# A change to a kernel

A Trainium2 kernel in Tile. Each change is traced through the code before it is run; then its result is given, and at the end why.

## The inputs

From the reference program:

~~~python
kernel_name = 'mk_gnn_resnorm_d1_gnn_r8_2c994b'
~~~

The reference program's inputs, by name, type and shape:

~~~text
x: float32 [6250, 64]
src: int32 [206250]
dst: int32 [206250]
edge_attr_64: float32 [206250, 64]
L0_gnn_u: float32 [1, 16]
L0_gnn_W1a: float32 [128, 128]
L0_gnn_b1a: float32 [128]
L0_gnn_W1b: float32 [64, 128]
L0_gnn_b1b: float32 [64]
L0_gnn_W2a: float32 [128, 128]
L0_gnn_b2a: float32 [128]
L0_gnn_W2b: float32 [64, 128]
L0_gnn_b2b: float32 [64]
L0_gnn_Wr: float32 [64, 128]
L0_gnn_br: float32 [64]
~~~

## The kernel

This version passes the check below. Parts that the changes do not touch are left out, as marked.

~~~python
from contextlib import ExitStack
import concourse.bass as bass
import concourse.tile as tile
from concourse import mybir
from concourse._compat import with_exitstack
from concourse.masks import make_identity
F32 = mybir.dt.float32
BF16 = mybir.dt.bfloat16
I32 = mybir.dt.int32
U16 = mybir.dt.uint16
AF = mybir.ActivationFunctionType
ALU = mybir.AluOpType
PSUM = bass.MemoryType.PSUM
DRAM = bass.MemoryType.DRAM
P = 128
EPS = 1e-5
GRP = 52
SUB = 4
RUNS = 4
RED = 8
@with_exitstack
def general_path(
# ... lines 23 to 39 left out
):
    nc = tc.nc
    N, D = x.shape
    H = w1aT.shape[1]
    E = src.shape[0]
    NT = E // P
    NB = N // P + 1
    assert E % P == 0 and N % P != 0 and 2 * D == P and H == P
    NS = -(-(NT + NB) // (RUNS * RED)) * RUNS * RED
    RUN = NS // RUNS
    NPAD = NS - NT
    W = D + 2
    const = ctx.enter_context(tc.tile_pool(name="const", bufs=1))
    dram = ctx.enter_context(tc.tile_pool(name="dram", bufs=1, space=DRAM))
    rows = dram.tile([P * NS, W], F32, name="rows")
    sums = dram.tile([P * NS, D + 1], F32, name="sums")
    by_edge = ctx.enter_context(ExitStack())
    ep = by_edge.enter_context(tc.tile_pool(name="edge", bufs=1))
    src_i = ep.tile([P, NT], I32, name="src_i")
    nc.sync.dma_start(src_i, src.rearrange("(p t) -> p t", p=P))
    dst_i = ep.tile([P, NT], I32, name="dst_i")
    nc.scalar.dma_start(dst_i, dst.rearrange("(p t) -> p t", p=P))
    ident = const.tile([P, P], F32, name="ident")
    make_identity(nc, ident)
    iota_i = const.tile([P, P], I32, name="iota_i")
    nc.gpsimd.iota(iota_i, pattern=[[1, P]], base=0, channel_multiplier=0)
    iota = const.tile([P, P], F32, name="iota")
    nc.vector.tensor_copy(iota, iota_i)
    diff_i = const.tile([P, P], I32, name="diff_i")
    nc.gpsimd.iota(diff_i, pattern=[[1, P]], base=0, channel_multiplier=-1)
    before = const.tile([P, P], F32, name="before")
    nc.vector.tensor_scalar(before, diff_i, 0.0, None, op0=ALU.is_gt)
    ones = const.tile([P, P], F32, name="ones")
    nc.vector.memset(ones, 1.0)
    part_i = const.tile([P, 1], I32, name="part_i")
    nc.gpsimd.iota(part_i, pattern=[[0, 1]], base=0, channel_multiplier=NS)
    q = ep.tile([P, NPAD], F32, name="q")
    nc.gpsimd.iota(q, pattern=[[P, NPAD]], base=0, channel_multiplier=1, allow_small_or_imprecise_dtypes=True)
    t_f = ep.tile([P, NS], F32, name="t_f")
    nc.gpsimd.iota(t_f, pattern=[[1, NS]], base=0, channel_multiplier=0, allow_small_or_imprecise_dtypes=True)
    padrow = const.tile([P, W], F32, name="padrow")
    nc.vector.memset(padrow, 0.0)
    nc.vector.memset(padrow[:, D + 1 : D + 2], -1.0)
    eps = const.tile([P, 1], F32, name="eps")
    nc.vector.memset(eps, EPS)
    def load(ap, name):
        t = const.tile(list(ap.shape), F32, name=name)
        nc.scalar.dma_start(t, ap)
        return t
    def column(ap, name):
        t = const.tile([ap.shape[0], 1], F32, name=name)
        nc.scalar.dma_start(t, ap.rearrange("(p o) -> p o", o=1))
        return t
    def row(ap, name):
        t = const.tile([P, ap.shape[0]], F32, name=name)
        nc.scalar.dma_start(t, bass.AP(tensor=ap.tensor, offset=ap.offset, ap=[[0, P], [1, ap.shape[0]]]))
        return t
# ... lines 97 to 102 left out
    ahead = 2
    assert NT % GRP == 0 and GRP % SUB == 0
    mp = by_edge.enter_context(tc.tile_pool(name="msg", bufs=ahead + 1))
    edge_v = edge.rearrange("(p t) f -> p t f", p=P)
    msgs = {}
    def loads(g):
        msg = mp.tile([P, GRP, 2 * D], F32, name="msg")
        msgs[g] = msg
        nc.sync.dma_start(msg[:, :, D:], edge_v[:, g * GRP : (g + 1) * GRP, :])
        for k in range(GRP):
            t = g * GRP + k
            nc.gpsimd.indirect_dma_start(
                out=msg[:, k, :D],
                out_offset=None,
                in_=x,
                in_offset=bass.IndirectOffsetOnAxis(ap=dst_i[:, t : t + 1], axis=0),
            )
    for g in range(min(ahead, ngrp)):
        loads(g)
    hi = ep.tile([P, NT], BF16, name="hi")
    aux = ep.tile([P, NT, 2], F32, name="aux")
    rowidx = ep.tile([P, NT], I32, name="rowidx")
    padidx = ep.tile([P, NPAD], I32, name="padidx")
    keep = const.tile([P, NS], F32, name="keep")
    lastidx = const.tile([P, NB], I32, name="lastidx")
    cross = const.tile([P, RUNS - 1, NB], F32, name="cross")
    running = [const.tile([P, NB], F32, name=f"running{i}") for i in range(2)]
    def to_rows(idx, slot_i, n, pool):
        a = pool.tile([P, n], I32, name="slot_lo")
        nc.vector.tensor_scalar(a, slot_i, P - 1, None, op0=ALU.bitwise_and)
        b = pool.tile([P, n], I32, name="slot_hi")
        nc.vector.tensor_scalar(b, slot_i, 7, None, op0=ALU.arith_shift_right)
        nc.vector.scalar_tensor_tensor(idx, a, float(NS), b, op0=ALU.mult, op1=ALU.add)
    with tc.tile_pool(name="sort", bufs=1) as sp, tc.tile_pool(name="sort_ps", bufs=1, space=PSUM) as spp:
        tmp_i = sp.tile([P, NT], I32, name="tmp_i")
        nc.vector.tensor_scalar(tmp_i, src_i, 7, None, op0=ALU.arith_shift_right)
        nc.vector.tensor_copy(hi, tmp_i)
        lo_i = sp.tile([P, NT], I32, name="lo_i")
# ... lines 141 to 143 left out
        cnt = sp.tile([P, NB], F32, name="cnt")
        mask0 = sp.tile([P, NT], BF16, name="mask0")
# ... lines 146 to 149 left out
        ps = spp.tile([P, 2, NB], F32, name="cnt_ps")
        nc.tensor.matmul(ps[:, 0, :], before, cnt, start=True, stop=True)
        nc.tensor.matmul(ps[:, 1, :], ones, cnt, start=True, stop=True)
        total = sp.tile([P, NB], F32, name="total")
        nc.vector.tensor_copy(total, ps[:, 1, :])
        tiles_i = sp.tile([P, NB], I32, name="tiles_i")
        nc.vector.tensor_scalar(tiles_i, total, 1.0, float(P - 1), op0=ALU.max, op1=ALU.add)
        tiles_s = sp.tile([P, NB], I32, name="tiles_s")
        nc.vector.tensor_scalar(tiles_s, tiles_i, 7, None, op0=ALU.arith_shift_right)
        tiles = sp.tile([P, NB], F32, name="tiles")
        nc.vector.tensor_copy(tiles, tiles_s)
        ends = sp.tile([P, NB], F32, name="ends")
        nc.vector.tensor_tensor_scan(ends, ones[:, :NB], tiles, 0.0, op0=ALU.mult, op1=ALU.add)
        starts = sp.tile([P, NB], F32, name="starts")
# ... lines 164 to 166 left out
        last = sp.tile([P, NB], F32, name="last")
        nc.vector.tensor_scalar(last, ends, -1.0, None, op0=ALU.add)
        part_f = sp.tile([P, 1], F32, name="part_f")
        nc.vector.tensor_copy(part_f, part_i)
        nc.vector.tensor_scalar(lastidx, last, part_f, None, op0=ALU.add)
        pads = sp.tile([P, NB], F32, name="pads")
        nc.vector.scalar_tensor_tensor(pads, tiles, float(P), total, op0=ALU.mult, op1=ALU.subtract)
        padend = sp.tile([P, NB], F32, name="padend")
        nc.vector.tensor_tensor_scan(padend, ones[:, :NB], pads, 0.0, op0=ALU.mult, op1=ALU.add)
        padstart = sp.tile([P, NB], F32, name="padstart")
        nc.vector.tensor_sub(padstart, padend, pads)
        pslot = sp.tile([P, NPAD], F32, name="pslot")
        nc.vector.tensor_copy(pslot, q)
        pedge = sp.tile([P, NPAD], F32, name="pedge")
# ... lines 181 to 185 left out
        pslot_i = sp.tile([P, NPAD], I32, name="pslot_i")
# ... lines 187 to 200 left out
    CH = min(8, ngrp)
    with (
        tc.tile_pool(name="slot", bufs=2) as slp,
        tc.tile_pool(name="slot1", bufs=1) as slp1,
        tc.tile_pool(name="orow", bufs=2) as op,
        tc.tile_pool(name="ew", bufs=3) as ew,
        tc.tile_pool(name="eps", bufs=2, space=PSUM) as eps_p,
    ):
        one16 = slp1.tile([P, CH * GRP], U16, name="one16")
        nc.vector.memset(one16, 1)
        state = {"i": 0}
        def slots(c0, c1):
            n = c1 - c0
            was, now = running[state["i"]], running[1 - state["i"]]
            state["i"] = 1 - state["i"]
            slot = slp1.tile([P, n], F32, name="slot", padded_shape=[P, CH * GRP])
            for b in range(NB):
                mask = slp.tile([P, n], U16, name="mask", padded_shape=[P, CH * GRP])
                nc.vector.tensor_scalar(mask, hi[:, c0:c1], float(b), None, op0=ALU.is_equal)
                scan = slp.tile([P, n], F32, name="scan", padded_shape=[P, CH * GRP])
                nc.vector.tensor_tensor_scan(
                    scan, one16[:, :n], mask, was[:, b : b + 1], op0=ALU.mult, op1=ALU.add
                )
                if b == 0:
                    nc.vector.tensor_copy(slot, scan)
                else:
                    nc.vector.copy_predicated(slot, mask, scan)
                if c1 < NT:
                    nc.scalar.copy(now[:, b : b + 1], scan[:, n - 1 : n])
            slot_i = slp1.tile([P, n], I32, name="slot_i", padded_shape=[P, CH * GRP])
            nc.vector.tensor_copy(slot_i, slot)
            to_rows(rowidx[:, c0:c1], slot_i, n, slp1)
        def scatter(idx, data):
            s = nc.gpsimd.indirect_dma_start(
                out=rows,
                out_offset=bass.IndirectOffsetOnAxis(ap=idx, axis=0),
                in_=data,
                in_offset=None,
            )
            tc.declare_no_dep(s.ins, group="slots", reason="each slot is written once")
            tc.add_to_no_dep_group("slots", s.ins)
        def edges(g):
            msg = msgs.pop(g)
            orow = op.tile([P, GRP, W], F32, name="orow")
            nc.scalar.copy(orow[:, :, D:], aux[:, g * GRP : (g + 1) * GRP, :])
            for k0 in range(0, GRP, SUB):
                tr = eps_p.tile([P, SUB * P], F32, name="tr")
                for j in range(SUB):
                    nc.tensor.transpose(tr[:, j * P : (j + 1) * P], msg[:, k0 + j, :], ident)
                mT = ew.tile([P, SUB * P], F32, name="mT")
                nc.vector.tensor_copy(mT, tr)
                p1 = eps_p.tile([P, SUB * P], F32, name="p1")
                nc.tensor.matmul(p1, w1a_t, mT, start=True, stop=True)
                h1 = ew.tile([P, SUB * P], F32, name="h1")
                nc.scalar.activation(h1, p1, AF.Relu, bias=b1a_t)
                p2 = eps_p.tile([P, SUB, D], F32, name="p2")
# ... lines 257 to 281 left out
    NF = N // P
    REM = N - NF * P
    np_ = ctx.enter_context(tc.tile_pool(name="node", bufs=1))
    zin = np_.tile([P, NB, 2 * D], F32, name="zin")
# ... lines 286 to 288 left out
    agg = np_.tile([P, NB, D + 1], F32, name="agg")
    ends_at = np_.tile([P, RUNS, D + 1], F32, name="ends_at")
    rows_v = rows.rearrange("(p r t) f -> p r t f", p=P, r=RUNS)
    sums_v = sums.rearrange("(p r t) f -> p r t f", p=P, r=RUNS)
    with (
        tc.tile_pool(name="rd", bufs=3) as rp,
        tc.tile_pool(name="rd_ps", bufs=6, space=PSUM) as rpp,
    ):
        was = None
        for t0 in range(0, RUN, RED):
            rt = rp.tile([P, RUNS, RED, W], F32, name="rt")
            nc.sync.dma_start(rt, rows_v[:, :, t0 : t0 + RED, :])
            oh = rp.tile([P, RUNS, RED, P], F32, name="oh")
# ... lines 302 to 307 left out
            acc = rp.tile([P, RUNS, RED, D + 1], F32, name="acc")
            for j in range(RED):
                ps = rpp.tile([P, RUNS, D + 1], F32, name="sum_ps")
# ... lines 311 to 324 left out
    with (
        tc.tile_pool(name="node1", bufs=1) as n1,
        tc.tile_pool(name="nw", bufs=3) as nw,
        tc.tile_pool(name="nw_ps", bufs=2, space=PSUM) as nps,
    ):
# ... lines 330 to 336 left out
        for r in range(RUNS - 1):
            part = n1.tile([P, NB, D + 1], F32, name="part")
# ... lines 339 to 345 left out
        xb = n1.tile([P, NB, D], F32, name="xb")
        nc.vector.tensor_add(xb, zin[:, :, :D], br_t[:, None, :].to_broadcast([P, NB, D]))
        rc = n1.tile([P, NB], F32, name="rc")
        y = n1.tile([P, NB, D], F32, name="y")
        mv = n1.tile([P, NB, 2], F32, name="mv")
        for b0 in range(0, NB, SUB):
            n = min(SUB, NB - b0)
            bs = slice(b0, b0 + n)
            nc.vector.tensor_scalar(rc[:, bs], agg[:, bs, D], 1.0, None, op0=ALU.max)
            nc.vector.reciprocal(rc[:, bs], rc[:, bs])
            nc.vector.tensor_tensor(
                zin[:, bs, D:], agg[:, bs, :D], rc[:, bs, None].to_broadcast([P, n, D]), op=ALU.mult
            )
            tr = nps.tile([P, SUB * P], F32, name="ntr")
            for j in range(n):
                nc.tensor.transpose(tr[:, j * P : (j + 1) * P], zin[:, b0 + j, :], ident)
            zT = nw.tile([P, SUB * P], F32, name="zT")
            nc.vector.tensor_copy(zT[:, : n * P], tr[:, : n * P])
            p1 = nps.tile([P, SUB * P], F32, name="np1")
            nc.tensor.matmul(p1[:, : n * P], w2a_t, zT[:, : n * P], start=True, stop=True)
            z1 = nw.tile([P, SUB * P], F32, name="z1")
            nc.scalar.activation(z1[:, : n * P], p1[:, : n * P], AF.Relu, bias=b2a_t)
            p2 = nps.tile([D, SUB * P], F32, name="np2")
            nc.tensor.matmul(p2[:, : n * P], w2b_t, z1[:, : n * P], start=True, stop=True)
            z2 = nw.tile([D, SUB * P], F32, name="z2")
            nc.scalar.activation(z2[:, : n * P], p2[:, : n * P], AF.Identity, bias=b2b_t)
            p3 = nps.tile([P, SUB, D], F32, name="np3")
# ... lines 373 to 377 left out
            st = nw.tile([P, SUB, 6], F32, name="st")
# ... lines 379 to 381 left out
        rstd = n1.tile([P, NB], F32, name="rstd")
# ... lines 383 to 390 left out
NG = 13
WIN = 64
STEP = 77
EPOCHS = (82, 17, 14, 7, 4)
HEAD = 325
FULL = (4, 8, 12, 16, 18)
BIG = 2.0**20
LATE = 4
BUFS = 3
RD = 6
SUMS, TILES = 3, 14
SEG = 25
PRE = 6
ROWS, EDGES, READS = 6, 4, 9
SPREAD = 4.8
EARLY = 14
CLEAR = 4
FAR = -1000.0
def order_of(ngr):
    return [i * STEP % ngr for i in range(ngr)]
# ... lines 411 to 433 left out
):
    nc = tc.nc
    D, N = xT.shape
    H = w1aT.shape[1]
    NT = srcT.shape[1]
    E = NT * P
    NB = N // P + 1
    NGR = NT // NG
    REM = N - (NB - 1) * P
    NE = len(EPOCHS)
    W = H + 2
    BLK = NG
    HALF = -(-NB // 2)
    T = BLK + 1
    order = order_of(NGR)
    assert NT % NG == 0 and NGR == sum(EPOCHS) and HEAD % BLK == 0 and sorted(order) == list(range(NGR))
    class Epoch:
        pass
    class Step:
        def __init__(self, epoch, at, lo, hi):
            self.epoch, self.at, self.lo, self.hi = epoch, at, lo, hi
    def by_bin(of_bin, of_rest):
        return [of_bin] * (NB - 1) + [of_rest]
    def edges_of(b, n):
        nodes = min(N, (b + 1) * P) - b * P
        mean = n * BLK * P * nodes * (1 / N - 1 / E)
        return nodes, mean, SPREAD * mean**0.5
    def low_of(b, n):
        _, mean, dev = edges_of(b, n)
        return max(0, int(mean - dev)) // P
    epochs, at_blk = [], 0
    for e, n in enumerate(EPOCHS):
        ep_ = Epoch()
        ep_.first, ep_.end = at_blk, at_blk + n
        at_blk += n
        taken = order[ep_.first : ep_.end]
        def top_of(b):
            nodes, mean, dev = edges_of(b, n)
            own = [
                min((g + 1) * N / NGR, b * P + nodes) - max(g * N / NGR, b * P)
                for g in taken
            ]
            own = sum(v for v in own if v > 0)
            rest = E % N if b == NB - 1 and NGR - 1 in taken else 0
            return -(-int(mean + own + rest + dev + 2 * SPREAD) // P)
        ep_.cap = by_bin(max(top_of(b) for b in range(NB - 1)), top_of(NB - 1))
        ep_.low = by_bin(low_of(0, n), low_of(NB - 1, n))
        ep_.steps, lo = [], by_bin(0, 0)
# ... lines 482 to 490 left out
    PADT = max(c - l for ep_ in epochs[:BUFS] for c, l in zip(ep_.cap, ep_.low))
    STRIDE = max(epochs[0].cap) * P
    for e, ep_ in enumerate(epochs[BUFS:]):
        assert all(a >= b for a, b in zip(epochs[e % BUFS].cap, ep_.cap))
    const = ctx.enter_context(tc.tile_pool(name="fconst", bufs=1))
    dram = ctx.enter_context(tc.tile_pool(name="fdram", bufs=1, space=DRAM))
    buffers = [dram.tile([NB * STRIDE, W], F32, name=f"rows{i}") for i in range(BUFS)]
    for e, ep_ in enumerate(epochs):
        ep_.rows = buffers[e % BUFS]
    relt = dram.tile([NGR, NG * P], BF16, name="relt")
    ytab = dram.tile([NB * P, H], F32, name="ytab")
    by_edge = ctx.enter_context(ExitStack())
    ep = by_edge.enter_context(tc.tile_pool(name="fedge", bufs=1))
    base_i = const.tile([1, NGR], I32, name="base_i")
    nc.sync.dma_start(base_i, first.rearrange("(o g) -> o g", o=1))
    at_i = const.tile([NGR, 1], I32, name="at_i")
    nc.sync.dma_start(at_i, first.rearrange("(g o) -> g o", o=1))
    rt_all = ep.tile([P, READS, RD * W], F32, name="rt")
    rts = [rt_all[:, i, :].rearrange("p (t f) -> p t f", f=W) for i in range(READS)]
    def lent(i, n):
        return rt_all.rearrange("p i f -> p (i f)")[:, i : i + n]
    src_i = lent(0, NT).bitcast(I32)
    nc.sync.dma_start(src_i[:, :HEAD], srcT[:, :HEAD])
    def load(ap, name):
        t = const.tile(list(ap.shape), F32, name=name)
        nc.sync.dma_start(t, ap)
        return t
    def column(ap, name):
        t = const.tile([ap.shape[0], 1], F32, name=name)
        nc.sync.dma_start(t, ap.rearrange("(p o) -> p o", o=1))
        return t
    w1x_t = const.tile([D + 1, H], F32, name="w1x_t")
    nc.scalar.dma_start(w1x_t[:D, :], w1aT[:D])
    nc.scalar.dma_start(w1x_t[D:, :], b1a.rearrange("(o p) -> o p", o=1))
    zT = const.tile([P, NB * P], F32, name="zT")
# ... lines 526 to 528 left out
    MV = 4
    mv = [const.tile([P, H], F32, name=f"mv{i}") for i in range(MV)]
# ... lines 531 to 534 left out
    iota_i = const.tile([P, P], I32, name="iota_i")
    nc.gpsimd.iota(iota_i, pattern=[[1, P]], base=0, channel_multiplier=0)
    diff_i = const.tile([P, P], I32, name="diff_i")
    nc.gpsimd.iota(diff_i, pattern=[[1, P]], base=0, channel_multiplier=-1)
    eye_b = const.tile([P, P], F32, name="eye_b")
    nc.vector.tensor_scalar(eye_b, diff_i, 0.0, BIG, op0=ALU.is_equal, op1=ALU.mult)
    ones = const.tile([P, P], F32, name="ones")
    nc.vector.memset(ones, 1.0)
    part_i = const.tile([P, 1], I32, name="part_i")
    nc.gpsimd.iota(part_i, pattern=[[0, 1]], base=0, channel_multiplier=1)
    part_f = const.tile([P, 1], F32, name="part_f")
    nc.vector.tensor_copy(part_f, part_i)
    for e, ep_ in enumerate(epochs):
        ep_.tot = const.tile([P, 2 * HALF], F32, name=f"tot{e}")
    win_i = const.tile([1, NGR], I32, name="win_i")
    nc.vector.tensor_scalar(win_i, base_i, float(N - WIN), None, op0=ALU.min)
    at_f = const.tile([NGR, 1], F32, name="at_f")
    nc.vector.tensor_scalar(at_f, at_i, float(N - WIN), None, op0=ALU.min)
    hi = ep.tile([P, NT], BF16, name="hi")
    lo = ep.tile([P, NT], BF16, name="lo")
    rowidx = ep.tile([P, NT], I32, name="rowidx")
    def bins(c0, c1):
        tmp_i = lent(NT, NT)[:, c0:c1].bitcast(I32)
        nc.vector.tensor_scalar(tmp_i, src_i[:, c0:c1], 7, None, op0=ALU.arith_shift_right)
        nc.vector.tensor_copy(hi[:, c0:c1], tmp_i)
        nc.vector.tensor_scalar(tmp_i, src_i[:, c0:c1], P - 1, None, op0=ALU.bitwise_and)
        nc.scalar.copy(lo[:, c0:c1], tmp_i)
    bins(0, HEAD)
    ident = const.tile([P, P], F32, name="ident")
    make_identity(nc, ident)
    padrow = const.tile([P, PADT * W], F32, name="padrow")
    nc.gpsimd.memset(padrow, 0.0)
    eps = const.tile([P, 1], F32, name="eps")
    nc.gpsimd.memset(eps, EPS)
    part = const.tile([P, NB, H + 1], F32, name="part")
    with (
        tc.tile_pool(name="orow", bufs=1) as op,
        tc.tile_pool(name="oh", bufs=2) as ohp,
        tc.tile_pool(name="node", bufs=4) as nodep,
        tc.tile_pool(name="cps", bufs=1, space=PSUM) as cpp,
        tc.tile_pool(name="slotp", bufs=1, space=PSUM) as slpp,
        tc.tile_pool(name="sps", bufs=2, space=PSUM) as spp,
        tc.tile_pool(name="hps", bufs=3, space=PSUM) as hp,
    ):
        by_slot = ctx.enter_context(ExitStack())
        rp = by_slot.enter_context(tc.tile_pool(name="rhs", bufs=1))
        slp = by_slot.enter_context(tc.tile_pool(name="slot", bufs=2))
        slp1 = by_slot.enter_context(tc.tile_pool(name="slot1", bufs=1))
        orows = [op.tile([P, BLK, W], F32, name=f"orow{i}") for i in range(ROWS)]
        for r in orows:
            nc.gpsimd.memset(r[:, :, H], 1.0)
        rhss = [rp.tile([P, NG * P], F32, name=f"rhs{i}") for i in range(EDGES)]
        def edges(g):
            nc.sync.dma_start(rhss[g % EDGES][:D, :], edgeT[:, g * NG * P : (g + 1) * NG * P])
        dst_i = lent(2 * NT, NG * P)[:NGR].bitcast(I32)
        nc.sync.dma_start(dst_i, dst.rearrange("(g e) -> g e", e=NG * P))
        edges(0)
        edges(1)
        rel = lent(2 * NT + NG * P, NG * P // 2)[:NGR].bitcast(BF16)
        nc.vector.tensor_scalar(rel, dst_i, at_f, None, op0=ALU.subtract)
        nc.sync.dma_start(relt, rel)
        out_of = const.tile([P, 2], F32, name="out_of")
        nc.vector.memset(out_of, 0.0)
        yv = ytab.rearrange("(b p) h -> p b h", p=P)
        for b0 in range(0, NB, SUB):
            n = min(SUB, NB - b0)
            ps = hp.tile([P, SUB, H], F32, name="h_ps")
            for j in range(n):
# ... lines 603 to 609 left out
        steady = cpp.tile([P, 512], F32, name="ramp")
        ramp = steady[:, :P]
        nc.vector.tensor_copy(ramp, iota_i)
        in_win = steady[:, P : P + 1]
        nc.vector.tensor_scalar(in_win, part_f, float(-D), None, op0=ALU.add)
        words = steady[:, P + 2 : P + 2 + HALF * T]
        nc.vector.memset(words, 1.0 + 0x3F80 * 2.0**-23)
        nc.vector.memset(words.rearrange("p (b t) -> p b t", t=T // 2)[:, :, 0], 1.0)
        on = words.bitcast(BF16)
        one_w = const.tile([P, P], BF16, name="one_w")
        nc.vector.memset(one_w, 1.0)
        before_w = const.tile([P, P], BF16, name="before_w")
        nc.vector.scalar_tensor_tensor(
            before_w, diff_i, 0.0, eye_b, op0=ALU.is_gt, op1=ALU.add
        )
        state = {"rt": 0, "bad": 3}
        none_b = const.tile([P, 2 * HALF], BF16, name="none_b")
        nc.vector.memset(none_b, 0.0)
        NBAD = 5 + 5 * NE + 2 * len(FULL)
        bad = const.tile([P, NBAD], F32, name="bad")
        nc.vector.memset(bad, 0.0)
        early = const.tile([P, 2 * HALF], F32, name="early")
        places = {}
        def place(lo, hi_):
            if (lo, hi_) not in places:
                places[lo, hi_] = const.tile([P, hi_ - lo], F32, name=f"place{lo}_{hi_}")
                for t0, n in tiles_of(lo, hi_):
                    at = slp.tile([P, 1], F32, name="at")
                    nc.vector.tensor_scalar(at, part_f, float(n), float(t0 * P), op0=ALU.mult, op1=ALU.add)
                    nc.vector.tensor_scalar(
                        places[lo, hi_][:, t0 - lo : t0 - lo + n], ramp[:, :n], at, None, op0=ALU.add
                    )
            return places[lo, hi_]
        def unused(ep_):
            st = ep_.steps[-1]
            for i, (b0, b1) in enumerate(((0, NB - 1), (NB - 1, NB))):
                n, c = b1 - b0, st.hi[b0] - st.lo[b0]
                m = const.tile([P, n * c], BF16, name=f"unused{epochs.index(ep_)}_{i}")
                nc.vector.tensor_tensor(
                    m.rearrange("p (b t) -> p b t", t=c),
                    place(st.lo[b0], st.hi[b0])[:, None, :].to_broadcast([P, n, c]),
                    ep_.tot[:, b0:b1, None].to_broadcast([P, n, c]),
                    op=ALU.is_ge,
                )
                ep_.unused = getattr(ep_, "unused", ()) + (m,)
        def wrong(tot, tiles, sign, pool):
            for b0, b1 in ((0, NB - 1), (NB - 1, NB)):
                if tiles[b0] > 0:
                    over = pool.tile([P, NB], F32, name="over")
                    nc.vector.tensor_scalar(
                        over[:, b0:b1], tot[:, b0:b1], float(tiles[b0] * P), None, op0=sign, op1=ALU.add,
                        accum_out=bad[:, state["bad"] :][:, :1],
                    )
                    state["bad"] += 1
        def tiles_of(lo, hi_):
            t0 = lo
            while t0 < hi_:
                n = -(-(hi_ - t0) // -(-(hi_ - t0) // RD))
                yield t0, n
                t0 += n
        def bins_of(k):
            ep_ = epoch_of[k]
            c0 = k * BLK
            oh = slp.tile([P, 2 * HALF * T], BF16, name="bins")
            had = slp.tile([P, 2 * HALF * T], BF16, name="had")
            by_bin = oh.rearrange("p (b t) -> p b t", t=T)
            was = none_b if k == ep_.first else state["had"][:, :, BLK]
            nc.vector.tensor_tensor(by_bin[:, :, 0], was, on.rearrange("p (b t) -> p b t", t=T)[:, :, 1], op=ALU.mult)
            nc.vector.tensor_tensor(
                by_bin[:, :, 1:],
                ramp[:, : 2 * HALF, None].to_broadcast([P, 2 * HALF, BLK]),
                hi[:, None, c0 : c0 + BLK].to_broadcast([P, 2 * HALF, BLK]),
                op=ALU.is_equal,
            )
            nc.vector.tensor_tensor_scan(had, on, oh, 0.0, op0=ALU.mult, op1=ALU.add)
            oh, had = (v.rearrange("p (b t) -> p b t", t=T) for v in (oh, had))
            state["had"] = had
            return oh, had
        def counts_of(oh, had):
            ps = slpp.tile([P, 2, 512], F32, name="cnt_ps")
            for i in range(2):
                v = ps[:, i, : HALF * T].rearrange("p (b t) -> p b t", t=T)
                b = slice(i * HALF, (i + 1) * HALF)
                nc.tensor.matmul(v, one_w, had[:, b, :], start=True, stop=False)
                nc.tensor.matmul(v[:, :, :BLK], before_w, oh[:, b, 1:], start=False, stop=True)
            return ps
        def slots(k, ps):
            ep_ = epoch_of[k]
            c0 = k * BLK
            at = (k - ep_.first) % SEG * BLK
            if at == 0:
                m = min(ep_.end - k, SEG) * BLK
                state["bin"] = slp1.tile([P, SEG * BLK], F32, name="bin_at")[:, :m]
                nc.vector.tensor_scalar(
                    state["bin"], hi[:, c0 : c0 + m], float(STRIDE), -BIG, op0=ALU.mult, op1=ALU.add
                )
            v = ps[:, :, : HALF * T].rearrange("p i (b t) -> p i b t", t=T)
            row = slp.tile([P, T], F32, name="row")
            nc.vector.tensor_reduce(row, v.rearrange("p i b t -> p t i b"), axis=mybir.AxisListType.XY, op=ALU.max)
            def by_now(t):
                nc.vector.tensor_copy(t.rearrange("p (i b) -> p i b", i=2), v[:, :, :, BLK])
            s = nc.vector.scalar_tensor_tensor(
                rowidx[:, c0 : c0 + BLK], row[:, :BLK], BIG + STRIDE - 1,
                state["bin"][:, at : at + BLK], op0=ALU.min, op1=ALU.add,
            )
            state["slots"] = s.ins
            if k + 1 == EARLY:
                by_now(early)
                wrong(early, epochs[0].low, ALU.is_gt, slp)
            for st in ep_.steps[:-1]:
                if k + 1 == st.at:
                    full = slp1.tile([P, 2 * HALF], F32, name="full")
                    by_now(full)
                    wrong(full, st.hi, ALU.is_lt, slp)
            if k + 1 == ep_.end:
                by_now(ep_.tot)
                unused(ep_)
                if (ep_.end - ep_.first) * BLK > 255:
                    most = slp.tile([P, 2 * HALF], F32, name="most")
                    nc.vector.tensor_scalar(
                        most, state["had"][:, :, BLK], 255.5, None, op0=ALU.is_gt, op1=ALU.add,
                        accum_out=bad[:, state["bad"] :][:, :1],
                    )
                    state["bad"] += 1
        def group(g):
            rhs = rhss[g % EDGES]
            if g > 1:
                edges(g)
            half = NG * P // 2
            rel = rhs[D:, :].bitcast(BF16).rearrange("p (h e) -> p h e", h=2)[:, :, half:]
            s = nc.sync.dma_start(
                rel, relt[g : g + 1, :].rearrange("o (h e) -> o h e", h=2).to_broadcast([WIN, 2, half])
            )
            with tc.issue_after(s.ins):
                w = nc.sync.value_load(win_i[0:1, g : g + 1], min_val=0, max_val=N - WIN)
            m = mv[g % MV]
            nc.sync.dma_start(m[D:, :], ytab[bass.ds(w, WIN), :])
            return rhs, rel, m
        def columns(g):
            rhs, rel, _ = made[g]
            nc.vector.tensor_tensor(
                rhs[D:, :].rearrange("p (h e) -> p h e", h=2), rel,
                in_win[D:, :, None].to_broadcast([WIN, 2, NG * P // 2]), op=ALU.is_equal,
            )
        made = {}
        def hidden(k, parts):
            orow = orows[k % ROWS]
            rhs, _, m = made[k]
            for k0, n in parts:
                ps = hp.tile([P, SUB, H], F32, name="h_ps")
                for j in range(n):
                    c = k0 + j
                    nc.tensor.matmul(ps[:, j, :], rhs[:, c * P : (c + 1) * P], m, start=True, stop=True)
                nc.scalar.activation(orow[:, k0 : k0 + n, :H], ps[:, :n, :], AF.Relu)
        def scatter(ep_, k):
            e, orow = epochs.index(ep_), orows[k % ROWS]
            for j in range(BLK):
                t = k * BLK + j
                s = nc.gpsimd.indirect_dma_start(
                    out=ep_.rows,
                    out_offset=bass.IndirectOffsetOnAxis(ap=rowidx[:, t : t + 1], axis=0),
                    in_=orow[:, j, :],
                    in_offset=None,
                )
                tc.declare_no_dep(s.ins, group=f"slots{e}", reason="each slot is written once")
                tc.add_to_no_dep_group(f"slots{e}", s.ins)
                tc.add_to_no_dep_group(f"block{k}", s.ins)
                scattered[t] = s.ins.name
                for i, st in enumerate(ep_.steps[:-1]):
                    if st.at <= k:
                        tc.declare_no_dep(s.ins, group=f"reads{i}", reason="later edges have later slots")
                if k < EARLY:
                    tc.declare_no_dep(s.ins, group="cleared", reason="no edge has these slots yet")
                if k == EARLY and j == 0:
                    for c in cleared:
                        tc.add_manual_dep(
                            s.ins, c.name,
                            mybir.DependencyInfo(mybir.DependencyClass.Sync, mybir.DependencyReason.DATA),
                            reason="edges may have these slots",
                        )
        cleared, scattered = [], {}
        def clear(e, i):
            ep_ = epochs[e]
            v = ep_.rows.rearrange("(b s) f -> b s f", b=NB)
            step = (NB - 1) // CLEAR
            parts = [(i * step, (i + 1) * step)] + [(NB - 1, NB)] * (i == CLEAR - 1)
            for b0, b1 in parts:
                c, l = ep_.cap[b0], ep_.low[b0]
                if c == l:
                    continue
                s = nc.scalar.dma_start(
                    v[b0:b1, l * P : c * P, :].rearrange("b (p r) f -> p b (r f)", p=P),
                    padrow[:, None, : (c - l) * W].to_broadcast([P, b1 - b0, (c - l) * W]),
                )
                if e == 0:
                    tc.declare_no_dep(s.ins, group="slots0", reason="no edge has these slots yet")
                    tc.add_to_no_dep_group("cleared", s.ins)
                    cleared.append(s.ins)
        def read(k, st, b0, nb, t0, n):
# ... lines 809 to 818 left out
            for t in range((st.at - 1) * BLK, st.at * BLK):
                tc.add_manual_dep(
# ... lines 821 to 825 left out
        def nodes_of(st, reads):
            ep_ = st.epoch
            res, at_tile = ohp.tile([P, TILES, P], F32, name="oh"), 0
            for b0, nb, t0, n, rt in reads:
                node = rt[:, :, H + 1]
                if st is ep_.steps[-1] and t0 + n > ep_.low[b0]:
                    rest = int(b0 == NB - 1)
                    at = (0 if rest else b0 * (st.hi[b0] - st.lo[b0])) + t0 - st.lo[b0]
                    node = nodep.tile([P, RD], F32, name="node")[:, : nb * n]
# ... lines 835 to 844 left out
            return res
        def summed(st, reads, oh, of_bin, done):
            last, at_tile = st is steps[-1], 0
            for b0, nb, t0, n, rt in reads:
# ... lines 849 to 860 left out
        def reads_of(st):
            res, b = [], 0
            while b < NB:
                lo, hi_ = st.lo[b], st.hi[b]
                nb, c = 1, hi_ - lo
                while b + nb < NB and (st.lo[b + nb], st.hi[b + nb]) == (lo, hi_) and (nb + 1) * c <= RD:
                    nb += 1
                res += [(b, nb, t0, n) for t0, n in tiles_of(lo, hi_)]
                b += nb
            return res
        def groups_of(st):
            res, bins_, tiles = [], 0, 0
            for b, nb, t0, n in reads_of(st):
                c = nb * (st.hi[b] - st.lo[b])
                if t0 == st.lo[b]:
                    if not res or bins_ + nb > SUMS or tiles + c > TILES:
                        res.append([])
                        bins_, tiles = 0, 0
                    bins_, tiles = bins_ + nb, tiles + c
                res[-1].append((b, nb, t0, n))
            return res
        class Sums:
            def __init__(self, k, st, reads):
                self.st, self.reads = st, [(*r, read(k, st, *r)) for r in reads]
                self.b0 = reads[0][0]
                self.nb = reads[-1][0] + reads[-1][1] - self.b0
        issued, marked, totals = [], [], []
        def mark():
            if issued:
                g = issued.pop(0)
                g.oh = nodes_of(g.st, g.reads)
                marked.append(g)
        def collect(n):
            while len(totals) > n:
                g = totals.pop(0)
                to = part[:, g.b0 : g.b0 + g.nb, :]
                if g.st is steps[0]:
                    nc.scalar.copy(to, g.ps[:, : g.nb, :])
                else:
                    nc.vector.tensor_add(to, to, g.ps[:, : g.nb, :])
        def sum_next():
            if not marked:
                mark()
            g = marked.pop(0)
            g.ps = spp.tile([P, SUMS, H + 1], F32, name="sum_ps")
            summed(g.st, g.reads, g.oh, lambda b: g.ps[:, b - g.b0, :], lambda b: None)
            totals.append(g)
            mark()
            collect(1)
        epoch_of = [ep_ for ep_ in epochs for _ in range(ep_.end - ep_.first)]
        groups_at = [[] for _ in range(NGR + LATE)]
        for st, after in zip(steps, steps[1:]):
            grs = groups_of(st)
# ... lines 914 to 916 left out
        to_issue = []
        def issue(k):
            while to_issue and sum(len(g.reads) for g in issued + marked) + len(to_issue[0][1]) <= READS:
                issued.append(Sums(k, *to_issue.pop(0)))
        clears = {2 + 2 * i: (0, i) for i in range(CLEAR)}
        for e in range(1, BUFS):
            clears.update({8 * e + 2 + 2 * i: (e, i) for i in range(CLEAR)})
        assert max(clears) < EPOCHS[0] and 2 * CLEAR < EARLY
        nq = zT
        xr = const.tile([P, NB, D], F32, name="xr")
        def nodes_ahead(b0):
            n = min(SUB, NB - b0)
            cols = slice(b0 * P, (b0 + n) * P)
            qp = hp.tile([P, SUB * P], F32, name="h_ps")
            nc.tensor.matmul(qp[:, : n * P], w2x_t, zT[: D + 1, cols], start=True, stop=True)
            xp = hp.tile([P, 2, SUB, D], F32, name="h_ps")
# ... lines 933 to 949 left out
        for g in range(3):
            made[g] = group(g)
        slots(0, counts_of(*bins_of(0)))
        columns(0)
        columns(1)
        for k, ep_ in enumerate(epoch_of):
            if k + 1 < NGR:
                ahead = bins_of(k + 1)
            if k + 3 < NGR:
                made[k + 3] = group(k + 3)
            due = len(issued) + len(marked) + len(to_issue)
            to_issue += groups_at[k]
            nc.scalar.copy(orows[k % ROWS][:, :, H + 1], lo[:, k * BLK : (k + 1) * BLK])
            hidden(k, ((0, 4), (4, 3), (7, 3)))
            if k == 0:
                bins(HEAD, NT)
                for i, o in enumerate((ALU.min, ALU.max)):
                    nc.vector.tensor_reduce(out_of[:NGR, i : i + 1], rel, axis=mybir.AxisListType.X, op=o)
            if k == 1:
                wn1b, wn2b = load(w1b, "wn1b"), load(w2b, "wn2b")
                b1b_c, b2b_c = column(b1b, "b1b_c"), column(b2b, "b2b_c")
                w2x_t = const.tile([D + 1, H], F32, name="w2x_t")
# ... lines 972 to 975 left out
                wrx_t = const.tile([D + 1, D], F32, name="wrx_t")
                nc.sync.dma_start(wrx_t[:D, :], wrT[D:])
                nc.sync.dma_start(wrx_t[D:, :], br.rearrange("(o p) -> o p", o=1))
            if k == 4:
                wps = slpp.tile([P, P], F32, name="cnt_ps")
                nc.tensor.matmul(wps, wn1b, w2m_t, start=True, stop=True)
                wam_t = const.tile([P, P], F32, name="wam_t")
                nc.vector.tensor_copy(wam_t, wps)
                wps = slpp.tile([P, D], F32, name="cnt_ps")
                nc.tensor.matmul(wps, wn2b, wrz_t, start=True, stop=True)
                wzz_t = const.tile([P, D], F32, name="wzz_t")
                nc.vector.tensor_copy(wzz_t, wps)
                nwzz_t = const.tile([P, D], F32, name="nwzz_t")
                nc.vector.tensor_scalar(nwzz_t, wps, -1.0, None, op0=ALU.mult)
                wps = slpp.tile([P, H + D], F32, name="cnt_ps")
                nc.tensor.matmul(wps[D : D + 1, :H], b1b_c, w2m_t, start=True, stop=True)
                nc.tensor.matmul(wps[D : D + 1, H:], b2b_c, wrz_t, start=True, stop=True)
                nc.vector.tensor_add(w2x_t[D:, :], w2x_t[D:, :], wps[D : D + 1, :H])
                nc.vector.tensor_add(wrx_t[D:, :], wrx_t[D:, :], wps[D : D + 1, H:])
                nc.vector.tensor_add(wrx_t[:D, :], wrx_t[:D, :], ident[:D, :D])
            if 0 <= k - PRE < -(-NB // SUB):
                nodes_ahead((k - PRE) * SUB)
            if k in clears:
                clear(*clears[k])
            issue(k)
            if k + 1 < NGR:
                ahead = counts_of(*ahead)
            if due > 0:
                sum_next()
                issue(k)
            hidden(k, ((10, 3),))
            made.pop(k)
            scatter(ep_, k)
            if k + 1 < NGR:
                slots(k + 1, ahead)
            for _ in range(due - 1):
                sum_next()
                issue(k)
            if due == 0:
                collect(0)
            if k + 2 < NGR:
                columns(k + 2)
        for k in range(NGR, NGR + LATE):
            to_issue += groups_at[k]
            issue(k)
            while issued or marked:
                sum_next()
                issue(k)
        collect(0)
        in_order.close()
        last = steps[-1]
        NF = N // P
        cnt_all = const.tile([P, NB], F32, name="cnt_all")
        by_slot.close()
        with tc.tile_pool(name="nw", bufs=2) as nw:
            pending = []
            def finish(b, ps):
                if not pending:
                    pending.append((b, nw.tile([P, SUB, H], F32, name="agg"), hp.tile([P, SUB * P], F32, name="h_ps")))
# ... lines 1035 to 1037 left out
                rc = nw.tile([P, 1], F32, name="rc")
                nc.vector.tensor_scalar(rc, ps[:, H:], 1.0, None, op0=ALU.max)
                nc.vector.reciprocal(rc, rc)
                nc.scalar.activation(agg[:, j, :], ps[:, :H], AF.Copy, scale=rc)
# ... lines 1042 to 1045 left out
            def nodes(b0, n, tr):
                cols = slice(b0 * P, (b0 + n) * P)
                aT = nw.tile([P, SUB * P], F32, name="aT")
                nc.scalar.copy(aT[:, : n * P], tr[:, : n * P])
                p1 = hp.tile([P, SUB * P], F32, name="h_ps")
                nc.tensor.matmul(p1[:, : n * P], wam_t, aT[:, : n * P], start=True, stop=True)
                nc.vector.tensor_max(nq[:, cols], nq[:, cols], p1[:, : n * P])
                p3 = hp.tile([P, SUB, D], F32, name="h_ps")
# ... lines 1054 to 1057 left out
                y = nw.tile([P, SUB, D], F32, name="y")
                nc.vector.tensor_add(y[:, :n, :], p3[:, :n, :], xr[:, b0 : b0 + n, :])
                st = nw.tile([P, SUB, 6], F32, name="st")
                mvr = nw.tile([P, SUB, 2], F32, name="mvr")
# ... lines 1062 to 1064 left out
                rstd = nw.tile([P, SUB], F32, name="rstd")
                nc.scalar.activation(rstd[:, :n], mvr[:, :n, 1], AF.Sqrt, bias=eps)
                nc.vector.reciprocal(rstd[:, :n], rstd[:, :n])
                off = nw.tile([P, SUB], F32, name="off")
# ... lines 1069 to 1071 left out
                for j in range(n):
                    nc.scalar.activation(
                        y[:, j, :], y[:, j, :], AF.Identity, bias=off[:, j : j + 1], scale=rstd[:, j : j + 1]
                    )
                full = min(n, NF - b0)
                if full > 0:
                    nc.scalar.dma_start(
# ... lines 1079 to 1082 left out
            def sum_last():
                reads = [pipe.pop(0)]
                oh, sums = nodes_of(last, reads), {}
                def of_bin(b):
                    if b not in sums:
                        sums[b] = spp.tile([P, SUMS, H + 1], F32, name="sum_ps")[:, 0, :]
                    return sums[b]
                summed(last, reads, oh, of_bin, lambda b: finish(b, sums[b]))
# ... lines 1091 to 1102 left out
            past = nw.tile([P, 1], F32, name="past")
            nc.vector.tensor_scalar(past, part_f, float(REM), None, op0=ALU.is_ge)
            nc.vector.tensor_add(cnt_all[:, NB - 1 :], cnt_all[:, NB - 1 :], past)
            none = nw.tile([P, NB], F32, name="none")
# ... lines 1107 to 1110 left out
            bad_ps = slpp.tile([P, NBAD], F32, name="cnt_ps")
            nc.tensor.matmul(bad_ps, ones, bad, start=True, stop=True)
            sum_bad = nw.tile([P, 1], F32, name="sum_bad")
# ... lines 1114 to 1116 left out
_WEIGHTS = ["W1a", "b1a", "W1b", "b1b", "W2a", "b2a", "W2b", "b2b", "Wr", "br"]
def kernel(**inputs):
# ... lines 1119 to 1127 left out
    of = (np.asarray(order_of(src.size // (P * NG)))[:, None] * (P * NG) + np.arange(P * NG)).reshape(-1)
# ... lines 1129 to 1146 left out
    ap = {
        k: nc.dram_tensor(k, a.shape, mybir.dt.from_np(a.dtype), kind="ExternalInput").ap()
# ... lines 1149 to 1151 left out
    out = nc.dram_tensor("out_dram", x.shape, F32, kind="ExternalOutput").ap()
    weights = [ap[k] for k in _WEIGHTS]
    with tile.TileContext(nc) as tc:
        with tc.tile_pool(name="flag", bufs=1) as fp:
            flag = fp.tile([P, 1], I32, name="flag")
# ... lines 1157 to 1164 left out
~~~

## The check

Each version is built for the chip and then run in the instruction-level simulator with its race detector on. The run must end, and the outputs must be finite and agree with the reference within bounds. A version can fail by a data race, a semaphore race, a deadlock, NaN or inf, wrong values, a read of memory that it has not written, or a refusal by the build. The simulator fills memory that was never written with NaN and refuses most reads of bytes that still belong to an earlier tile. Tile gives a tile its slot at its first write; tiles of one tag take their slots in the order in which the code first writes them, while other ready work may be reordered; a deadlock over slots is found when the kernel is built.

## Change 1, to the kernel above

~~~diff
--- before.py
+++ after.py
@@ -401,7 +401,7 @@
 SUMS, TILES = 3, 14
 SEG = 25
 PRE = 6
-ROWS, EDGES, READS = 6, 4, 9
+ROWS, EDGES, READS = 5, 4, 9
 SPREAD = 4.8
 EARLY = 14
 CLEAR = 4
@@ -569,7 +569,7 @@
     part = const.tile([P, NB, H + 1], F32, name="part")
     with (
         tc.tile_pool(name="orow", bufs=1) as op,
-        tc.tile_pool(name="oh", bufs=2) as ohp,
+        tc.tile_pool(name="oh", bufs=3) as ohp,
         tc.tile_pool(name="node", bufs=4) as nodep,
         tc.tile_pool(name="cps", bufs=1, space=PSUM) as cpp,
         tc.tile_pool(name="slotp", bufs=1, space=PSUM) as slpp,
@@ -667,6 +667,7 @@
                 n = -(-(hi_ - t0) // -(-(hi_ - t0) // RD))
                 yield t0, n
                 t0 += n
+        hads = {}
         def bins_of(k):
             ep_ = epoch_of[k]
             c0 = k * BLK
@@ -683,7 +684,7 @@
             )
             nc.vector.tensor_tensor_scan(had, on, oh, 0.0, op0=ALU.mult, op1=ALU.add)
             oh, had = (v.rearrange("p (b t) -> p b t", t=T) for v in (oh, had))
-            state["had"] = had
+            state["had"] = hads[k] = had
             return oh, had
         def counts_of(oh, had):
             ps = slpp.tile([P, 2, 512], F32, name="cnt_ps")
@@ -727,7 +728,7 @@
                 if (ep_.end - ep_.first) * BLK > 255:
                     most = slp.tile([P, 2 * HALF], F32, name="most")
                     nc.vector.tensor_scalar(
-                        most, state["had"][:, :, BLK], 255.5, None, op0=ALU.is_gt, op1=ALU.add,
+                        most, hads[k][:, :, BLK], 255.5, None, op0=ALU.is_gt, op1=ALU.add,
                         accum_out=bad[:, state["bad"] :][:, :1],
                     )
                     state["bad"] += 1
@@ -952,15 +953,19 @@
         slots(0, counts_of(*bins_of(0)))
         columns(0)
         columns(1)
+        ahead = bins_of(1)
         for k, ep_ in enumerate(epoch_of):
-            if k + 1 < NGR:
-                ahead = bins_of(k + 1)
             if k + 3 < NGR:
                 made[k + 3] = group(k + 3)
             due = len(issued) + len(marked) + len(to_issue)
             to_issue += groups_at[k]
             nc.scalar.copy(orows[k % ROWS][:, :, H + 1], lo[:, k * BLK : (k + 1) * BLK])
+            if k + 1 < NGR:
+                counts = counts_of(*ahead)
             hidden(k, ((0, 4), (4, 3), (7, 3)))
+            if k + 2 < NGR:
+                columns(k + 2)
+                ahead = bins_of(k + 2)
             if k == 0:
                 bins(HEAD, NT)
                 for i, o in enumerate((ALU.min, ALU.max)):
@@ -977,17 +982,17 @@
                 nc.sync.dma_start(wrx_t[:D, :], wrT[D:])
                 nc.sync.dma_start(wrx_t[D:, :], br.rearrange("(o p) -> o p", o=1))
             if k == 4:
-                wps = slpp.tile([P, P], F32, name="cnt_ps")
+                wps = hp.tile([P, P], F32, name="h_ps")
                 nc.tensor.matmul(wps, wn1b, w2m_t, start=True, stop=True)
                 wam_t = const.tile([P, P], F32, name="wam_t")
                 nc.vector.tensor_copy(wam_t, wps)
-                wps = slpp.tile([P, D], F32, name="cnt_ps")
+                wps = hp.tile([P, D], F32, name="h_ps")
                 nc.tensor.matmul(wps, wn2b, wrz_t, start=True, stop=True)
                 wzz_t = const.tile([P, D], F32, name="wzz_t")
                 nc.vector.tensor_copy(wzz_t, wps)
                 nwzz_t = const.tile([P, D], F32, name="nwzz_t")
                 nc.vector.tensor_scalar(nwzz_t, wps, -1.0, None, op0=ALU.mult)
-                wps = slpp.tile([P, H + D], F32, name="cnt_ps")
+                wps = hp.tile([P, H + D], F32, name="h_ps")
                 nc.tensor.matmul(wps[D : D + 1, :H], b1b_c, w2m_t, start=True, stop=True)
                 nc.tensor.matmul(wps[D : D + 1, H:], b2b_c, wrz_t, start=True, stop=True)
                 nc.vector.tensor_add(w2x_t[D:, :], w2x_t[D:, :], wps[D : D + 1, :H])
@@ -998,23 +1003,18 @@
             if k in clears:
                 clear(*clears[k])
             issue(k)
-            if k + 1 < NGR:
-                ahead = counts_of(*ahead)
-            if due > 0:
-                sum_next()
-                issue(k)
-            hidden(k, ((10, 3),))
-            made.pop(k)
-            scatter(ep_, k)
-            if k + 1 < NGR:
-                slots(k + 1, ahead)
-            for _ in range(due - 1):
-                sum_next()
-                issue(k)
+            for i in range(max(due, 1)):
+                if due > 0:
+                    sum_next()
+                    issue(k)
+                if i == 0 and k + 1 < NGR:
+                    slots(k + 1, counts)
+                if i == min(1, max(due, 1) - 1):
+                    hidden(k, ((10, 3),))
+                    made.pop(k)
+                    scatter(ep_, k)
             if due == 0:
                 collect(0)
-            if k + 2 < NGR:
-                columns(k + 2)
         for k in range(NGR, NGR + LATE):
             to_issue += groups_at[k]
             issue(k)
~~~

### Trace

1. The diff in order.
 - ROWS goes 6 to 5: five `orow` tiles, indexed `k % ROWS`.
 - Pool `oh` goes from 2 to 3 buffers.
 - `hads` is new; `bins_of` stores `had` under k, and `most` reads `hads[k]`.
 - `bins_of(1)` moves before the loop; inside, trip k does `counts_of` for k+1 early, then `columns(k + 2)` and `bins_of(k + 2)`.
 - At k == 4 three `wps` tiles move from tag `cnt_ps` to `h_ps`.
 - The tail becomes one loop: `sum_next`, `slots(k + 1)`, then `hidden`, `made.pop`, `scatter`. The old `columns` at the end goes.

2. Space. H is 128 (`zT` and `w1x_t` agree with P-wide use), so W = 130 and one orow is 13*130*4 = 6760 bytes. One `oh` tile is 14*128*4 = 7168 bytes. Growth is about 400 bytes per partition. The total cannot be formed because several tile lines are left out, so this remains a small open risk of refusal. PSUM pools keep their buffers: 1 bank for `ramp`, 2 banks for the one `cnt_ps` buffer ([P,2,512] fp32), 2 for `sum_ps`, 3 for `h_ps`, which is 8 banks as the Trainium skill's PSUM page counts them.

3. Does five orows let `hidden(k)` overwrite rows still being scattered? `orows[k % ROWS]` at k=5 is the tile of k=0. The scatter reads `in_=orow[:, j, :]` and the no-dep declarations name DRAM row groups, slots and clears. The orow reads are ordinary tracked reads of an SBUF tile, so the `lo` copy and the Relu at k=5 wait for scatter 0's completion. Column H is set by the memset on all five tiles at the start and is not written by `hidden` or the copy (columns :H and H+1). The wait costs time only.

4. Bins by hand. Before the loop: `bins_of(0)`, `counts_of`, `slots(0)`, `columns(0)`, `columns(1)`, `bins_of(1)`. Trip 0: counts for 1, then `bins_of(2)`. Trip 50: counts for 51, bins of 52, slots of 51. NGR = 82+17+14+7+4 = 124, so trip 122 counts 123 and makes no bins; trip 123 skips counts, slots, columns and bins, and `counts` from trip 122 is not read. Each block gets exactly one `bins_of` in ascending order, so `state["had"]` is the previous block's when `was` is read. At k=82 `was = none_b` still holds by `k == ep_.first`.

5. Could tags `bins` and `had`, with two buffers, run out? When `had(k+2)` is first written it needs the slot of `had(k)`. Readers of `had(k)`: `bins_of(k+1)`, `counts_of` for k (trip k-1), and `most` in `slots(k)` (trip k-1). All are traced earlier. Live at once are k+1 and k+2, which fill two slots. With `state["had"]`, `most` would have read block k+2; `hads[k]` gives 81's flags when `slots(81)` runs in trip 80, although `bins_of(82)` has already replaced the state. That tile is not released until its last reader, and `bins_of(83)`, which takes its slot, comes in trip 81, after that reader.

6. Does `hi` exist when read early? `bins(HEAD, NT)` runs in trip 0 after `bins_of(2)`, which reads columns 26 to 38, below HEAD = 325. The first bins past 325 are block 25's, from trip 23. `slots(0)` reads `hi[:, 0:325]`, and the next `bin_at` is for block 25 in trip 24. The bytes are written by then.

7. `cnt_ps` has one buffer and is now occupied from early in the trip until `slots(k+1)`. A `wps` of that tag at k == 4 would be first written while counts for 5 are still needed, and its slot would be released only by a later `slots(5)`. The change moves all three to `h_ps`: [P,128], [P,64] and [P,192] fp32, at most 768 bytes, inside the 2 KiB bank. Their readers follow immediately (`wam_t`, `wzz_t`, `nwzz_t`, the two `tensor_add`s), so the three slots recycle against `hidden`'s and no live tile is held across. Output row `wps[D : D + 1]` starts at partition 64 as before, VectorE has one PSUM input in each. `bad_ps` comes after the loop, when no counts are live.

8. Accumulation in `cnt_ps`: each `start=True` matmul over `HALF * T` columns opens its own bank, followed by the accumulate over `[:, :, :BLK]`. `hidden`'s matmuls now issue after the pair, into other banks, so the zero-region clear described in the Trainium skill's PSUM page does not reach these sums.

9. Columns. `columns(k+2)` at trip 0 needs `made[2]`, from `for g in range(3)`; at trip 50 `made[52]` came from trip 49; the last is `columns(123)` in trip 121, with `made[123]` from trip 120. `rhss[(k+3) % EDGES]`, loaded earlier in the trip, is the buffer of k-1, whose last `hidden` is traced in trip k-1. `columns(k+2)` touches a different buffer from k, k+1 and k+3. The `rel` used at k == 0 by `out_of` is the enclosing name, not `columns`' local one.

10. The new tail. due=0 or 1: i=0 only, with `min(1, 0) = 0`, so slots, hidden, pop and scatter happen once. due=3: i=0 sum and slots; i=1 sum then hidden and scatter; i=2 sum. `sum_next` runs due times in every case. `hidden` for columns 10 to 12 precedes `scatter` in the same branch, and `rowidx` for k was written by `slots(k)` in trip k-1.

11. Are more reads traced before `scatter(k)` now, with an ordering lost? Reads of a step use `scattered` of block `st.at - 1`; the first `issue(k)` already stood before `scatter(k)`, and `to_issue` is filled before it, so entries come from earlier trips. For intermediate steps the scatter declares `reads{i}` when `st.at <= k`, on the ground that later edges have later slots, which holds whichever is traced first. For reused buffers, such as epoch 3 at block 113 into `rows0`, no declaration covers the older epoch's reads visible here, so the tracked dependency stays. Lines inside `read` are left out.

12. `state["slots"]` now names k+1's instruction before `scatter(k)` and the second sum. Any edge to it points backward in trace order, and `slots(k+1)` depends only on counts traced earlier, so no cycle follows from the printed lines. `ep_.tot` and `unused` of epoch 0 are written in trip 80, before its last-step reads can have been marked. Slots of `oh` (3) and `sum_ps` (2, with `collect(1)` leaving one) suffice for one marked group plus one in use.

13. Weighing: the riskiest new access is `most` reading block k's flags after the next block's bins exist; `hads[k] = had` with two live slots closes it, and the `h_ps` tag closes the counterpart deadlock on `cnt_ps`. What is left is the unformed SBUF total and the left-out readers. The forecast is a pass, with refusal for space the next candidate.

Verdict before the run: it passes the check (chance of passing: 83 in 100).

### Result

The version passed the check. It also gave the right result on a Trainium2 chip.

## Why change 1 passed

A near version deadlocked:

~~~text
DeadlockException: Deadlock detected!
Tile cnt_ps_749 (needed by I-750, InstMatmult from kernel.py::986) is waiting for a slot of tag 'cnt_ps' (without tag= or offset=, a tile's tag is its name) of pool 'slotp' (bufs=1); all of that tag's slots are held by cnt_ps_722.
If the tiles on a line above must be live at the same time, raise bufs= for their tag or give some of them another tag.
  line 1154, in kernel: with tile.TileContext(nc) as tc:
~~~

From that version to this one:

~~~diff
--- before.py
+++ after.py
@@ -983,9 +983,9 @@
                 nc.sync.dma_start(wrx_t[D:, :], br.rearrange("(o p) -> o p", o=1))
             if k == 4:
-                wps = slpp.tile([P, P], F32, name="cnt_ps")
+                wps = hp.tile([P, P], F32, name="h_ps")
                 nc.tensor.matmul(wps, wn1b, w2m_t, start=True, stop=True)
                 wam_t = const.tile([P, P], F32, name="wam_t")
                 nc.vector.tensor_copy(wam_t, wps)
-                wps = slpp.tile([P, D], F32, name="cnt_ps")
+                wps = hp.tile([P, D], F32, name="h_ps")
                 nc.tensor.matmul(wps, wn2b, wrz_t, start=True, stop=True)
                 wzz_t = const.tile([P, D], F32, name="wzz_t")
@@ -993,5 +993,5 @@
                 nwzz_t = const.tile([P, D], F32, name="nwzz_t")
                 nc.vector.tensor_scalar(nwzz_t, wps, -1.0, None, op0=ALU.mult)
-                wps = slpp.tile([P, H + D], F32, name="cnt_ps")
+                wps = hp.tile([P, H + D], F32, name="h_ps")
                 nc.tensor.matmul(wps[D : D + 1, :H], b1b_c, w2m_t, start=True, stop=True)
                 nc.tensor.matmul(wps[D : D + 1, H:], b2b_c, wrz_t, start=True, stop=True)
~~~

The easiest place to break is the one-buffer tag `cnt_ps` of pool `slotp`. `counts = counts_of(*ahead)` now runs near the top of the trip, and its tile stays needed until `slots(k + 1, counts)` near the end.

In trip 4 the `if k == 4:` block lies between those two. The changed line `wps = hp.tile([P, P], F32, name="h_ps")` keeps that block off the tag. The near version has `wps = slpp.tile([P, P], F32, name="cnt_ps")` there. Its build reports that `cnt_ps_749`, needed by matmult I-750, waits for a slot held by `cnt_ps_722`. The message places I-750 at line 986, which by the hunk's line numbers is the `wps` matmul with `wn1b`. In the printed lines only counts tiles take that tag before it, and the last of them, for block 5, is the one still held.

The deciding rule comes from the message and the given slot rule: tiles of one tag take slots in the order of first write, and with `bufs=1` a second must wait for release. The last reader of the first, `slots(5, counts)`, is written after the block. What kept that reader from being moved ahead of the block is not printed; `in_order.close()` hints at an order set in left-out lines.

The old kernel had the same `wps` lines safely. There `ahead = counts_of(*ahead)` came after the `if k == 4:` block, and `slots(4, ...)` had finished with the earlier counts in trip 3.

On `h_ps`, with three buffers, each `wps` is at most 768 bytes and is read within the block.

The trace in hindsight. Step 7 decided it: it traced the one-buffer conflict on `cnt_ps` in trip 4 before any message was shown.

False words:
- Step 4, "`counts` from trip 122 is not read", is false unless it means in trip 123: `slots(k + 1, counts)` reads it in trip 122 as `slots(123, counts)`.
- Step 5, "would have read block k+2": inside `slots(k)`, `state["had"]` would hold block k+1; for `slots(81)` that is block 82.
- Step 12, "depends only on counts": `slots` also reads `state["bin"]`, made from `hi`, which is also written earlier.
- Step 11, "so entries come from earlier trips", does not hold for `to_issue`: `to_issue += groups_at[k]` adds this trip's groups before `issue(k)`.

The pass settles step 2's space doubt. Steps 11 and 12 rested partly on left-out lines: the body of `read` and the filling of `groups_at`. Step 12's "before its last-step reads can have been marked" is a guess from those.

To carry over. When a change moves the first write of a single-buffer tile earlier in a loop trip, check every other tile of that tag written between the new place and the first tile's last read, including those in branches taken in one trip only.
